# A change to a kernel

A Trainium2 kernel in raw Bass. Each change is traced through the code before it is run; then its result is given, and at the end why.

## The inputs

The reference program's inputs, by name, type and shape:

~~~text
x: float32 [32, 32, 256]
cond_2048: float32 [32, 256]
L0_cond_coupling: float32 [256, 256]
L0_cond_bias: float32 [256]
L0_ffn_router_w: float32 [256, 32]
L0_ffn_w_gate: float32 [32, 256, 96]
L0_ffn_w_up: float32 [32, 256, 96]
L0_ffn_w_down: float32 [32, 96, 256]
L0_ffn_ws_gate: float32 [256, 512]
L0_ffn_ws_up: float32 [256, 512]
L0_ffn_ws_down: float32 [512, 256]
~~~

## The kernel

This version passes the check below. Parts that the changes do not touch are left out, as marked.

~~~python
import concourse.bass as bass
from concourse import mybir
from contextlib import ExitStack
F32 = mybir.dt.float32
F16 = mybir.dt.float16
ALU = mybir.AluOpType
ACT = mybir.ActivationFunctionType
P = 128
B, T, H = 32, 32, 256
E, I, SI, TOPK = 32, 96, 512, 4
NH = H // P
SPC = P // B
NC = T // SPC
SW = NH * B
GT = 4
GC = GT * P
NG = (E * I + SI) // GC
NGR = E * I // GC
UW = 8 * I
NU = E // 8 + 1
NCONV = 3 * NH * NU
HID = NG * GC
STG = 4 * SPC
DT, EPS, ALPHA, BETA, CLAMP = 0.01, 0.08, 0.7, 0.8, 20.0
CQ = [DT / 2, DT / 2, DT, DT / 6]
CP = [v * EPS for v in CQ]
CPSUM = [DT / 6 * EPS * w for w in (1, 2, 2, 1)]
PSHIFT = ALPHA / BETA
WSCALE = 16.0
CSCALE = 1.0 / WSCALE / 16.0
LOW = -1.0e30
HIGH = 1.0e30
def build(nc, x, cond, coupling, bias, router_w, w_gate, w_up, w_down, ws_gate, ws_up, ws_down, out):
    ctx = ExitStack()
    with ctx:
        def sb(name, shape, dt=F32):
            return ctx.enter_context(nc.sbuf_tensor(name, shape, dt))
        def pb(name, shape, dt=F32):
            return ctx.enter_context(nc.psum_tensor(name, shape, dt))
        def sem(name):
            return ctx.enter_context(nc.semaphore(name))
# ... lines 42 to 44 left out
        bias_row = sb("bias_row", [NH, P])
        bias_dt = sb("bias_dt", [P, NH])
# ... lines 47 to 50 left out
        router = sb("router", [P, NH, E])
        identf = sb("identf", [P, P])
        ident16 = sb("ident16", [P, P], F16)
        q_new = sb("q_new", [P, NH, SPC, B])
        q_raw = sb("q_raw", [P, NH, B])
# ... lines 56 to 63 left out
        sq = sb("sq", [P, NH, B])
        cubic = sb("cubic", [P, NH, B])
        base = sb("base", [P, NH, B])
        base3 = sb("base3", [P, NH, B])
        qdp = sb("qdp", [P, 4, NH, B])
        qd_half = sb("qd_half", [P, NH, B])
        qd_full = sb("qd_full", [P, NH, B])
        dq = sb("dq", [P, 3, NH, B])
        dsum = sb("dsum", [P, 4, NH, B])
        slope = sb("slope", [P, NH, B])
        pk = sb("pk", [P, 4, NH, B])
        pacc = sb("pacc", [P, 4, NH, B])
        stage_g = sb("stage_g", [P, 2, NH, UW])
        stage_u = sb("stage_u", [P, 2, NH, UW])
        stage_d = sb("stage_d", [P, 2, UW // P, H])
        wg_hi = sb("wg_hi", [P, NH, HID], F16)
        wg_lo = sb("wg_lo", [P, NH, HID], F16)
        wu_hi = sb("wu_hi", [P, NH, HID], F16)
        wu_lo = sb("wu_lo", [P, NH, HID], F16)
        wd = sb("wd", [P, HID // P, 2, H], F16)
        silu = sb("silu", [P, 2, GC])
        hid = sb("hid", [P, NG, GC])
        hid_hi = sb("hid_hi", [P, NG, GC], F16)
        hid_lo = sb("hid_lo", [P, NG, GC], F16)
# ... lines 88 to 99 left out
        comb = sb("comb", [P, E])
        part = sb("part", [P, H])
        ps_gate = [pb(f"ps_gate{i}", [P, GC]) for i in range(2)]
        ps_up = [pb(f"ps_up{i}", [P, GC]) for i in range(2)]
        ps_hidT = pb("ps_hidT", [P, 2 * GT, P], F16)
        ps_out = pb("ps_out", [P, 2 * H])
        ps_scan = pb("ps_scan", [P, GC])
        ps_misc = pb("ps_misc", [P, GC])
        ps_logit = ps_misc[:, 0:E]
        ps_coupled = ps_scan[:, 0:SW].rearrange("p (n b) -> p n b", n=NH)
        cond_in, bias_in, coup_in, router_in = sem("cond_in"), sem("bias_in"), sem("coup_in"), sem("router_in")
        x0_in, x_in = sem("x0_in"), sem("x_in")
        w_in = [[sem(f"w{kind}_in{u}") for kind in "gud"] for u in range(NU)]
        zeroed, ident_ok, consts_ok = sem("zeroed"), sem("ident_ok"), sem("consts_ok")
        coup_mm, coup_hi_ok, coup_lo_ok, cond_mm, bias_mm = (
            sem("coup_mm"), sem("coup_hi_ok"), sem("coup_lo_ok"), sem("cond_mm"), sem("bias_mm"))
        bias_ok, xT_mm, drive_ok = sem("bias_ok"), sem("xT_mm"), sem("drive_ok")
        drive_now_ok = sem("drive_now_ok")
        w_hi_ok, w_lo_ok = sem("w_hi_ok"), sem("w_lo_ok")
        y_ok, p_ok, coupled = sem("y_ok"), sem("p_ok"), sem("coupled")
        th_hi_ok, th_ok, th_lo_ok = sem("th_hi_ok"), sem("th_ok"), sem("th_lo_ok")
        sq_ok, qd_ok, dq_ok, dsum_ok = sem("sq_ok"), sem("qd_ok"), sem("dq_ok"), sem("dsum_ok")
        qdp_pool, qdp_ok = sem("qdp_pool"), sem("qdp_ok")
        slope_ok, cubic_ok, base_ok, base3_ok, pacc_ok, raw_ok = (
            sem("slope_ok"), sem("cubic_ok"), sem("base_ok"), sem("base3_ok"), sem("pacc_ok"),
            sem("raw_ok"))
        qhi_ok, qlo_ok, tok_ok = sem("qhi_ok"), sem("qlo_ok"), sem("tok_ok")
        gate_mm, up_mm, hidT_mm, down_mm = sem("gate_mm"), sem("up_mm"), sem("hidT_mm"), sem("down_mm")
        silu_ok, hid_ok, hhi_ok, hlo_ok, hidT_ok = (
            sem("silu_ok"), sem("hid_ok"), sem("hhi_ok"), sem("hlo_ok"), sem("hidT_ok"))
        logit_mm, logit_ok, half_ok, tz_ok = sem("logit_mm"), sem("logit_ok"), sem("half_ok"), sem("tz_ok")
        route_step = sem("route_step")
        part_ok, res_ok, out_sent = sem("part_ok"), sem("res_ok"), sem("out_sent")
        def first(c):
            return isinstance(c, int) and c == 0
        def arg(s, k):
            return q_new[:, :, (s - 1) % SPC, :] if k == 0 else y[:, k - 1, :, :]
        def pieces_for(g):
            return 3 * NH * min(NU, ((g + 1) * GC - 1) // UW + 1)
# ... lines 139 to 147 left out
        PIECES_0 = [[i] for i in range(STG)]
        PIECES_1 = [[STG + i] if STG + i < NCONV else [] for i in range(STG)]
        NO_PIECES = [[]] * STG
        def ps_xT(c, n):
            bank = (ps_gate[1], ps_up[0], ps_up[1], ps_out)[c % 4]
            return bank[:, n * P:(n + 1) * P]
        TURN_LAG, DOWN_LAG = 3, 5
        BLOCK = 3 * H * GT + 2 * 3 * NH * GC + 2 * GT * P
        def slot_at(b, columns):
            return (b * BLOCK + columns) * STG // (NG * BLOCK)
        MATRIX = [[] for _ in range(2 * STG)]
# ... lines 159 to 175 left out
        def after(kind, g):
            return max(i for i, units in enumerate(MATRIX) if any(u[:2] == (kind, g) for u in units)) + 1
        def segments(g):
            out, unit, end = [], g * GC, (g + 1) * GC
            while unit < end:
                e = unit // I
                stop = min(end, (e + 1) * I if e < E else unit + GC // 4)
                out.append((e if e < E else None, unit - g * GC, stop - g * GC))
                unit = stop
            return out
        VECTOR, SCALAR = ([[] for _ in range(2 * STG)] for _ in range(2))
        vector_load, scalar_load = [0] * STG, [0] * STG
        vector_load[1] = vector_load[2] = 400
        VECTOR_ROOM, SCALAR_ROOM = 1180, 1060
        def place(table, load, room, item, columns, slot):
            while load[slot % STG] + columns > room:
                slot += 1
            load[slot % STG] += columns
            table[slot].append(item)
            return slot
        at = after("down", NG - 1)
        for j in range(2):
            at = place(VECTOR, vector_load, VECTOR_ROOM, ("finish", 0, j), H + 60, at)
        for g in range(NG):
            at = place(SCALAR, scalar_load, SCALAR_ROOM, ("silu", g, 0), GC, after("gate", g))
            at = max(at, after("up", g))
            for j, (_, a, b) in enumerate(segments(g)):
                at = place(VECTOR, vector_load, VECTOR_ROOM, ("product", g, j), b - a + 100, at)
            at = place(SCALAR, scalar_load, SCALAR_ROOM, ("high", g, 0), GC, at + 1)
            for j in range(2):
                at = place(VECTOR, vector_load, VECTOR_ROOM, ("low", g, j), GC // 2 + 60, at + 1 - j)
            assert at < min(i for i, u in enumerate(MATRIX) if ("turn", g, 0) in u) + 1, (g, at)
            at = after("turn", g)
            for j in range(2):
                at = place(SCALAR, scalar_load, SCALAR_ROOM, ("turned", g, j), GC, at)
# ... lines 211 to 247 left out
        def _(pool):
# ... lines 249 to 254 left out
            def sums(c, s, k):
# ... lines 256 to 259 left out
                def tanh_low():
                    pool.wait_ge(th_ok, n + 1)
                    tt(th_lo[:, :, :], th[:, :, :], th_hi[:, :, :], sub).then_inc(th_lo_ok, 1)
                pool.wait_ge(y_ok, n + 1)
                if k == 0:
                    if s == 0:
                        pool.wait_ge(drive_now_ok, c + 1)
                    tt(qd_half[:, :, :], q, d, add).then_inc(qd_ok, 1)
                    tanh_low()
                    pool.wait_ge(qd_ok, 2 * done + 1)
                    pool.wait_ge(p_ok, n + 1)
                    tt(qdp[:, 0, :, :], qd_half[:, :, :], pk[:, 0, :, :], sub).then_inc(qdp_pool, 1)
                    tt(qd_full[:, :, :], qd_half[:, :, :], d, add).then_inc(qd_ok, 1)
                    return
                if k == 1:
                    pool.wait_ge(p_ok, n + 1)
                    tt(qdp[:, 1, :, :], qd_half[:, :, :], pk[:, 1, :, :], sub).then_inc(qdp_pool, 1)
                    tanh_low()
                    tt(dq[:, 0, :, :], arg(s, k), q, sub).then_inc(dq_ok, 1)
                    pool.wait_ge(dq_ok, 3 * done + 1)
                    tt(dsum[:, 0, :, :], dq[:, 0, :, :], d, add).then_inc(dsum_ok, 1)
                    return
                tt(dq[:, k - 1, :, :], arg(s, k), q, sub).then_inc(dq_ok, 1)
                tanh_low()
                pool.wait_ge(dq_ok, 3 * done + k)
                for i in (1, 2) if k == 2 else (3,):
                    pool.wait_ge(dsum_ok, 4 * done + i)
                    tt(dsum[:, i, :, :], dsum[:, i - 1, :, :], dq[:, k - 1, :, :], add).then_inc(dsum_ok, 1)
            def q_low(c, s):
                n = c * SPC + s + 1
                pool.wait_ge(y_ok, 4 * n + 1)
                pool.wait_ge(qhi_ok, n)
                if s == 0 and not first(c):
                    pool.wait_ge(tok_ok, 2 * c)
                nc.gpsimd.tensor_tensor(q_lo[:, :, s, :], q_new[:, :, s, :], q_hi[:, :, s, :], ALU.subtract)\
                    .then_inc(qlo_ok, 1)
            def chunk(c):
                for s in range(SPC):
                    for k in range(4):
                        sums(c, s, k)
                        if k == 0 and s > 0:
                            q_low(c, s - 1)
                q_low(c, SPC - 1)
# ... lines 303 to 307 left out
        def _(act):
            act.wait_ge(coup_mm, 1)
            nc.scalar.activation(coup_hi[:, :, :], ps_gate[0][:, :].rearrange("p (n m) -> p n m", n=NH), ACT.Copy,
                                 scale=WSCALE).then_inc(coup_hi_ok, 1)
            act.wait_ge(bias_mm, 1)
            nc.scalar.activation(bias_dt[:, :], ps_misc[:, 0:NH], ACT.Copy, scale=DT / 2, bias=-PSHIFT * DT / 2)\
                .then_inc(bias_ok, 1)
            act.wait_ge(bias_ok, 1)
            def drive_of(c):
                act.wait_ge(xT_mm, c + 1)
                for n in range(NH):
                    nc.scalar.activation(drive[:, c, n, :, :], ps_xT(c, n).rearrange("p (s b) -> p s b", b=B),
                                         ACT.Identity, scale=DT / 2, bias=bias_dt[:, n:n + 1]).then_inc(drive_ok, 1)
            def tanh(c, s, k):
                act.wait_ge(y_ok, c * STG + 4 * s + k + 1)
                nc.scalar.activation(th_hi[:, :, :], arg(s, k), ACT.Tanh).then_inc(th_hi_ok, 1)
                nc.scalar.activation(th[:, :, :], arg(s, k), ACT.Tanh).then_inc(th_ok, 1)
                nc.scalar.activation(sq[:, :, :], arg(s, k), ACT.Square).then_inc(sq_ok, 1)
            def q_high(c, s):
                act.wait_ge(y_ok, 4 * (c * SPC + s + 1) + 1)
                if s == 0 and not first(c):
                    act.wait_ge(tok_ok, 2 * c)
                nc.scalar.activation(q_hi[:, :, s, :], q_new[:, :, s, :], ACT.Copy).then_inc(qhi_ok, 1)
            def split_high(piece):
                u, kind, n = piece // (3 * NH), piece // NH % 3, piece % NH
                if n == 0:
                    act.wait_ge(w_in[u][kind], 16 if kind == 2 else 16 * NH)
                src, hi, _ = weight_piece(u, kind, n)
                nc.scalar.activation(hi, src, ACT.Copy, scale=WSCALE).then_inc(w_hi_ok, 1)
            def silu_of(f, g):
                act.wait_ge(gate_mm, NG * f + g + 1)
                if g >= 2:
                    act.wait_ge(hid_ok, NG * f + g - 1)
                elif not first(f):
                    act.wait_ge(hid_ok, NG * f)
                nc.scalar.activation(silu[:, g % 2, :], ps_gate[g % 2][:, :], ACT.Silu, scale=1 / WSCALE)\
                    .then_inc(silu_ok, 1)
            def hidden_high(f, g):
                act.wait_ge(hid_ok, NG * f + g + 1)
                nc.scalar.activation(hid_hi[:, g, :], hid[:, g, :], ACT.Copy).then_inc(hhi_ok, 1)
            def hidden_turned(f, g, j):
                act.wait_ge(hidT_mm, NG * f + g + 1)
                half = slice(j * GT, (j + 1) * GT)
                nc.scalar.activation(hidT[:, g, half, :], ps_hidT[:, half, :], ACT.Copy).then_inc(hidT_ok, 1)
            def route_tanh(f):
                act.wait_ge(half_ok, f + 1)
                nc.scalar.activation(tz[:, :], logit[:, 0:E], ACT.Tanh, scale=0.5, bias=half_max[:, 0:1])\
                    .then_inc(tz_ok, 1)
            def ffn_work(f, items):
                for kind, g, j in items:
                    if kind == "silu":
                        silu_of(f, g)
                    elif kind == "high":
                        hidden_high(f, g)
                    else:
                        hidden_turned(f, g, j)
            def chunk(c, scan, ffn, pieces, before=True):
                for i in range(STG):
                    s, k = i // 4, i % 4
                    if scan:
                        tanh(c, s, k)
                        if k == 0 and s > 0:
                            q_high(c, s - 1)
                    if ffn and i == 2:
                        route_tanh(c - 1)
                    for piece in pieces[i]:
                        split_high(piece)
                    if scan and not ffn and i > STG - NC:
                        drive_of(i - (STG - NC))
                    if ffn and before:
                        ffn_work(c - 2, SCALAR[i + STG])
                    if ffn:
                        ffn_work(c - 1, SCALAR[i])
                if scan:
                    q_high(c, SPC - 1)
# ... lines 383 to 391 left out
        def _(dve):
            stt, tt, ts = nc.vector.scalar_tensor_tensor, nc.vector.tensor_tensor, nc.vector.tensor_scalar
            dve.wait_ge(coup_hi_ok, 1)
            stt(out=coup_lo[:, :, :], in0=ps_gate[0][:, :].rearrange("p (n m) -> p n m", n=NH), scalar=WSCALE,
                in1=coup_hi[:, :, :], op0=ALU.mult, op1=ALU.subtract).then_inc(coup_lo_ok, 1)
            dve.wait_ge(cond_mm, 1)
            c0 = ps_coupled
            nc.vector.tensor_copy(q_new[:, :, SPC - 1, :], c0).then_inc(y_ok, 1)
            ts(pk[:, 0, :, :], c0, -PSHIFT, DT / 2, ALU.add, ALU.mult).then_inc(p_ok, 1)
            def before_coupling(c, s, k):
                n, done = c * STG + 4 * s + k, c * SPC + s
                yk, q = arg(s, k), arg(s, 0)
                dve.wait_ge(y_ok, n + 1)
                dve.wait_ge(p_ok, n + 1)
                stt(out=slope[:, :, :], in0=pk[:, k, :, :], scalar=-BETA * 2 / DT, in1=yk, op0=ALU.mult, op1=ALU.add)\
                    .then_inc(slope_ok, 1)
                if k >= 2:
                    if k == 2:
                        dve.wait_ge(qd_ok, 2 * done + 2)
                    stt(out=qdp[:, k, :, :], in0=pk[:, k, :, :], scalar=-CQ[k] * 2 / DT,
                        in1=qd_full[:, :, :] if k == 2 else q, op0=ALU.mult, op1=ALU.add).then_inc(qdp_ok, 1)
                dve.wait_ge(sq_ok, n + 1)
                stt(out=cubic[:, :, :], in0=sq[:, :, :], scalar=-3.0, in1=yk, op0=ALU.add, op1=ALU.mult)\
                    .then_inc(cubic_ok, 1)
                dve.wait_ge(slope_ok, n + 1)
                if k < 3:
                    stt(out=pk[:, k + 1, :, :], in0=slope[:, :, :], scalar=CP[k] * DT / 2, in1=pk[:, 0, :, :],
                        op0=ALU.mult, op1=ALU.add).then_inc(p_ok, 1)
                if k > 0:
                    dve.wait_ge(pacc_ok, 4 * done + k)
                stt(out=pacc[:, k, :, :], in0=slope[:, :, :], scalar=CPSUM[k] * DT / 2,
                    in1=pacc[:, k - 1, :, :] if k > 0 else pk[:, 0, :, :],
                    op0=ALU.mult, op1=ALU.add).then_inc(pacc_ok, 1)
                dve.wait_ge(cubic_ok, n + 1)
                if k < 2:
                    dve.wait_ge(qdp_pool, 2 * done + k + 1)
                else:
                    dve.wait_ge(qdp_ok, 2 * done + k - 1)
                stt(out=base[:, :, :], in0=cubic[:, :, :], scalar=-CQ[k] / 3, in1=qdp[:, k, :, :],
                    op0=ALU.mult, op1=ALU.add).then_inc(base_ok, 1)
                dve.wait_ge(base_ok, n + 1)
                if k == 3:
                    dve.wait_ge(dsum_ok, 4 * (done + 1))
                    stt(out=base3[:, :, :], in0=dsum[:, 3, :, :], scalar=1 / 3, in1=base[:, :, :],
                        op0=ALU.mult, op1=ALU.add).then_inc(base3_ok, 1)
                    dve.wait_ge(pacc_ok, 4 * (done + 1))
                    ts(pk[:, 0, :, :], pacc[:, 3, :, :], (CLAMP - PSHIFT) * DT / 2, (-CLAMP - PSHIFT) * DT / 2, ALU.min, ALU.max)\
                        .then_inc(p_ok, 1)
                    dve.wait_ge(base3_ok, done + 1)
            def after_coupling(c, s, k):
                n, done = c * STG + 4 * s + k, c * SPC + s
                dve.wait_ge(coupled, n + 1)
                if k < 3:
                    stt(out=y[:, k, :, :], in0=ps_coupled, scalar=CQ[k] / WSCALE, in1=base[:, :, :],
                        op0=ALU.mult, op1=ALU.add).then_inc(y_ok, 1)
                    return
                stt(out=q_raw[:, :, :], in0=ps_coupled, scalar=CQ[3] / WSCALE, in1=base3[:, :, :],
                    op0=ALU.mult, op1=ALU.add).then_inc(raw_ok, 1)
                dve.wait_ge(raw_ok, done + 1)
                if s == 0 and not first(c):
                    dve.wait_ge(logit_mm, c)
                ts(q_new[:, :, s, :], q_raw[:, :, :], CLAMP, -CLAMP, ALU.min, ALU.max).then_inc(y_ok, 1)
            def copy_chunk(c):
                if not first(c):
                    dve.wait_ge(up_mm, NG * c)
                dve.wait_ge(qhi_ok, SPC * (c + 1))
                nc.vector.tensor_copy(tok_hi[:, :, :], q_hi[:, :, :, :].rearrange("p n s b -> p n (s b)"))\
                    .then_inc(tok_ok, 1)
                dve.wait_ge(qlo_ok, SPC * (c + 1))
                nc.vector.tensor_copy(tok_lo[:, :, :], q_lo[:, :, :, :].rearrange("p n s b -> p n (s b)"))\
                    .then_inc(tok_ok, 1)
            def split_low(piece):
                u, kind, n = piece // (3 * NH), piece // NH % 3, piece % NH
                dve.wait_ge(w_hi_ok, piece + 1)
                src, hi, lo = weight_piece(u, kind, n)
                stt(out=lo, in0=src, scalar=WSCALE, in1=hi, op0=ALU.mult, op1=ALU.subtract).then_inc(w_lo_ok, 1)
            LINKS = 10
            def route_pick(f):
                r = LINKS * f
                dve.wait_ge(logit_mm, f + 1)
                if first(f):
                    dve.wait_ge(consts_ok, 1)
                nc.vector.tensor_copy(logit[:, 0:E], ps_logit).then_inc(route_step, 1)
                nc.vector.max(out=top8[:, :], in_=ps_logit).then_inc(route_step, 1)
                dve.wait_ge(route_step, r + 2)
                nc.vector.memset(top8[:, TOPK:8], LOW).then_inc(route_step, 1)
                dve.wait_ge(route_step, r + 3)
                ts(half_max[:, :], top8[:, 0:1], -0.5, None, ALU.mult).then_inc(half_ok, 1)
                nc.vector.match_replace(out=marked[:, :], in_to_replace=top8[:, :], in_values=logit[:, :],
                                        imm_value=HIGH).then_inc(route_step, 1)
            def route_weights(f):
                r = LINKS * f
                if not first(f):
                    dve.wait_ge(hid_ok, NG * f)
                dve.wait_ge(tz_ok, f + 1)
                ts(ez_den[:, :], tz[:, :], -1.0, 1.0, ALU.mult, ALU.add).then_inc(route_step, 1)
                dve.wait_ge(route_step, r + 5)
                nc.vector.reciprocal(ez_rec[:, :], ez_den[:, :]).then_inc(route_step, 1)
                dve.wait_ge(route_step, r + 6)
                stt(out=ez[:, :], in0=tz[:, :], scalar=1.0, in1=ez_rec[:, :], op0=ALU.add, op1=ALU.mult)\
                    .then_inc(route_step, 1)
                dve.wait_ge(route_step, r + 7)
                stt(out=ez_top[:, :], in0=marked[:, 0:E], scalar=HIGH, in1=ez[:, :], op0=ALU.is_ge, op1=ALU.mult,
                    accum_out=ez_sum[:, :]).then_inc(route_step, 1)
                dve.wait_ge(route_step, r + 8)
                nc.vector.reciprocal(ez_inv[:, :], ez_sum[:, :]).then_inc(route_step, 1)
                dve.wait_ge(route_step, r + 9)
                ts(comb[:, :], ez_top[:, :], ez_inv[:, 0:1], CSCALE, ALU.mult, ALU.mult).then_inc(route_step, 1)
            def hidden(f, g, j):
                if j == 0:
                    dve.wait_ge(silu_ok, NG * f + g + 1)
                    dve.wait_ge(up_mm, NG * f + g + 1)
                    if g == 0:
                        dve.wait_ge(route_step, LINKS * (f + 1))
                e, a, b = segments(g)[j]
                last = stt(out=hid[:, g, a:b], in0=ps_up[g % 2][:, a:b],
                           scalar=CSCALE if e is None else comb[:, e:e + 1], in1=silu[:, g % 2, a:b],
                           op0=ALU.mult, op1=ALU.mult)
                if j == len(segments(g)) - 1:
                    last.then_inc(hid_ok, 1)
            def hidden_low(f, g, j):
                if j == 0:
                    dve.wait_ge(hhi_ok, NG * f + g + 1)
                half = slice(j * GC // 2, (j + 1) * GC // 2)
                tt(hid_lo[:, g, half], hid[:, g, half], hid_hi[:, g, half], ALU.subtract).then_inc(hlo_ok, 1)
# ... lines 517 to 523 left out
            def ffn_work(f, items):
                for kind, g, j in items:
                    if kind == "product":
                        hidden(f, g, j)
                    elif kind == "low":
                        hidden_low(f, g, j)
                    else:
                        finish(f, j)
            def chunk(c, scan, ffn, pieces, before=True):
                if scan:
                    if isinstance(c, int):
                        dve.wait_ge(drive_ok, NH * (1 if c == 0 else NC))
                    if not first(c):
                        dve.wait_ge(dsum_ok, 4 * SPC * c)
                    nc.vector.tensor_copy(drive_now[:, :, :, :], drive[:, c, :, :, :]).then_inc(drive_now_ok, 1)
                for i in range(STG):
                    s, k = i // 4, i % 4
                    if scan:
                        before_coupling(c, s, k)
                    for piece in pieces[i]:
                        split_low(piece)
                    if ffn and before:
                        ffn_work(c - 2, VECTOR[i + STG])
                    if ffn:
                        ffn_work(c - 1, VECTOR[i])
                    if scan:
                        after_coupling(c, s, k)
                    if ffn and i == 1:
                        route_pick(c - 1)
                    if ffn and i == 2:
                        route_weights(c - 1)
                if scan:
                    copy_chunk(c)
            chunk(0, True, False, PIECES_0)
            chunk(1, True, True, PIECES_1, before=False)
            with dve.Fori(2, NC) as c:
                chunk(c, True, True, NO_PIECES)
            chunk(NC, False, True, NO_PIECES)
# ... lines 562 to 564 left out
        def _(pe):
            mm = nc.tensor.matmul
            def x_transposed(c):
                if c == 0:
                    pe.wait_ge(x0_in, 16 * SPC)
                elif c == 1:
                    pe.wait_ge(x_in, 16 * SPC)
                if c >= 4:
                    pe.wait_ge(drive_ok, NH * (c - 3))
                for n in range(NH):
                    last = nc.tensor.transpose(ps_xT(c, n), x_tok[:, c, n * P:(n + 1) * P], identf[:, :])
                last.then_inc(xT_mm, 1)
            def couple(c, s, k):
                n = c * STG + 4 * s + k
                pe.wait_ge(th_hi_ok, n + 1)
                for m in range(NH):
                    to = slice(m * P, (m + 1) * P)
                    acc = ps_scan[:, m * B:(m + 1) * B]
                    mm(acc, coup_hi[:, 0, to], th_hi[:, 0, :], start=True, stop=False)
                    mm(acc, coup_hi[:, 1, to], th_hi[:, 1, :], start=False, stop=False)
                    mm(acc, coup_lo[:, 0, to], th_hi[:, 0, :], start=False, stop=False)
                    mm(acc, coup_lo[:, 1, to], th_hi[:, 1, :], start=False, stop=False)
                    pe.wait_ge(th_lo_ok, n + 1)
                    mm(acc, coup_hi[:, 0, to], th_lo[:, 0, :], start=False, stop=False)
                    last = mm(acc, coup_hi[:, 1, to], th_lo[:, 1, :], start=False, stop=True)
                last.then_inc(coupled, 1)
            def project(ps, hi, lo, g, i):
                n, term = i // 3, i % 3
                tok, w = ((tok_hi, hi), (tok_hi, lo), (tok_lo, hi))[term]
                return mm(ps[:, :], tok[:, n, :], w[:, n, g * GC:(g + 1) * GC], start=(i == 0), stop=(i == 3 * NH - 1))
            def unit(f, kind, g, i, weights_new):
                n = NG * f + g
                if kind == "gate":
# ... lines 598 to 607 left out
                    if i == 3 * NH - 1:
                        last.then_inc(gate_mm, 1)
                elif kind == "up":
                    if i == 0:
                        if g >= 2:
                            pe.wait_ge(hid_ok, n - 1)
                        elif g == 0 and not first(f):
                            pe.wait_ge(hid_ok, n)
                    last = project(ps_up[g % 2], wu_hi, wu_lo, g, i)
                    if i == 3 * NH - 1:
                        last.then_inc(up_mm, 1)
                elif kind == "turn":
                    pe.wait_ge(hlo_ok, 2 * (n + 1))
                    if g > 0 or not first(f):
                        pe.wait_ge(hidT_ok, 2 * n)
# ... lines 623 to 626 left out
                else:
# ... lines 628 to 635 left out
                              start=False, stop=final, skip_group_check=True)
                    if i == GT - 1:
                        last.then_inc(down_mm, 1)
            def logits(f):
                for n in range(NH):
                    last = mm(ps_logit, q_new[:, n, :, :].rearrange("p s b -> p (s b)"), router[:, n, :],
                              start=(n == 0), stop=(n == NH - 1))
                last.then_inc(logit_mm, 1)
            def chunk(c, scan, ffn, weights_new=False, before=True):
                if ffn:
                    if weights_new:
                        pe.wait_ge(router_in, 16)
                        pe.wait_ge(drive_ok, NH * NC)
                    pe.wait_ge(y_ok, c * STG + 1)
                    logits(c - 1)
                for i in range(STG):
                    s, k = i // 4, i % 4
                    if scan:
                        couple(c, s, k)
                    if scan and not ffn and i > STG - NC:
                        x_transposed(i - (STG - NC))
                    if ffn and before:
                        for kind, g, j in MATRIX[i + STG]:
                            unit(c - 2, kind, g, j, False)
                    if ffn:
                        for kind, g, j in MATRIX[i]:
                            unit(c - 1, kind, g, j, weights_new)
# ... lines 663 to 670 left out
            for n in range(NH):
                last = nc.tensor.transpose(ps_scan[:, n * B:(n + 1) * B], cond_row[:, n * P:(n + 1) * P],
                                           identf[0:B, 0:B])
            last.then_inc(cond_mm, 1)
            pe.wait_ge(bias_in, 16)
            nc.tensor.transpose(ps_misc[:, 0:NH], bias_row[:, :], identf[0:NH, 0:NH]).then_inc(bias_mm, 1)
            x_transposed(0)
            pe.wait_ge(coup_lo_ok, 1)
            pe.wait_ge(p_ok, 1)
            chunk(0, True, False)
            chunk(1, True, True, weights_new=True, before=False)
            with pe.Fori(2, NC) as c:
# ... lines 683 to 687 left out
_INS = ["x", "cond_2048", "L0_cond_coupling", "L0_cond_bias", "L0_ffn_router_w", "L0_ffn_w_gate", "L0_ffn_w_up",
        "L0_ffn_w_down", "L0_ffn_ws_gate", "L0_ffn_ws_up", "L0_ffn_ws_down"]
_OUTS = [((B, T, H), "float32")]
def kernel(**inputs):
# ... lines 692 to 697 left out
    for name in _INS:
        a = _np.ascontiguousarray(inputs[name])
        arrays[f"in_{name}_dram"] = a
        args.append(nc.dram_tensor(f"in_{name}_dram", a.shape, _mybir.dt.from_np(a.dtype), kind="ExternalInput").ap())
    for i, (shape, dtype) in enumerate(_OUTS):
        dt = _mybir.dt.from_np(_np.dtype(dtype))
        args.append(nc.dram_tensor(f"out_{i}_dram", shape, dt, kind="ExternalOutput").ap())
# ... lines 705 to 708 left out
~~~

## The check

Each version is built for the chip and then run in the instruction-level simulator with its race detector on. The run must end, and the outputs must be finite and agree with the reference within bounds. A version can fail by a data race, a semaphore race, a deadlock, NaN or inf, wrong values, a read of memory that it has not written, or a refusal by the build. The simulator fills memory that was never written with NaN and refuses most reads of bytes that still belong to an earlier tile.

## Change 1, to the kernel above

~~~diff
--- before.py
+++ after.py
@@ -24,7 +24,6 @@
 DT, EPS, ALPHA, BETA, CLAMP = 0.01, 0.08, 0.7, 0.8, 20.0
 CQ = [DT / 2, DT / 2, DT, DT / 6]
 CP = [v * EPS for v in CQ]
-CPSUM = [DT / 6 * EPS * w for w in (1, 2, 2, 1)]
 PSHIFT = ALPHA / BETA
 WSCALE = 16.0
 CSCALE = 1.0 / WSCALE / 16.0
@@ -64,15 +63,16 @@
         sq = sb("sq", [P, NH, B])
         cubic = sb("cubic", [P, NH, B])
         base = sb("base", [P, NH, B])
-        base3 = sb("base3", [P, NH, B])
         qdp = sb("qdp", [P, 4, NH, B])
         qd_half = sb("qd_half", [P, NH, B])
         qd_full = sb("qd_full", [P, NH, B])
         dq = sb("dq", [P, 3, NH, B])
-        dsum = sb("dsum", [P, 4, NH, B])
+        dsum = sb("dsum", [P, 5, NH, B])
         slope = sb("slope", [P, NH, B])
         pk = sb("pk", [P, 4, NH, B])
-        pacc = sb("pacc", [P, 4, NH, B])
+        psum = sb("psum", [P, 4, NH, B])
+        p_three = sb("p_three", [P, NH, B])
+        p_clip = sb("p_clip", [P, NH, B])
         stage_g = sb("stage_g", [P, 2, NH, UW])
         stage_u = sb("stage_u", [P, 2, NH, UW])
         stage_d = sb("stage_d", [P, 2, UW // P, H])
@@ -81,7 +81,7 @@
         wu_hi = sb("wu_hi", [P, NH, HID], F16)
         wu_lo = sb("wu_lo", [P, NH, HID], F16)
         wd = sb("wd", [P, HID // P, 2, H], F16)
-        silu = sb("silu", [P, 2, GC])
+        silu = sb("silu", [P, 4, GC])
         hid = sb("hid", [P, NG, GC])
         hid_hi = sb("hid_hi", [P, NG, GC], F16)
         hid_lo = sb("hid_lo", [P, NG, GC], F16)
@@ -100,12 +100,11 @@
         comb = sb("comb", [P, E])
         part = sb("part", [P, H])
         ps_gate = [pb(f"ps_gate{i}", [P, GC]) for i in range(2)]
-        ps_up = [pb(f"ps_up{i}", [P, GC]) for i in range(2)]
+        ps_up = [pb(f"ps_up{i}", [P, GC]) for i in range(3)]
         ps_hidT = pb("ps_hidT", [P, 2 * GT, P], F16)
         ps_out = pb("ps_out", [P, 2 * H])
         ps_scan = pb("ps_scan", [P, GC])
-        ps_misc = pb("ps_misc", [P, GC])
-        ps_logit = ps_misc[:, 0:E]
+        ps_logit = ps_scan[:, SW:SW + E]
         ps_coupled = ps_scan[:, 0:SW].rearrange("p (n b) -> p n b", n=NH)
         cond_in, bias_in, coup_in, router_in = sem("cond_in"), sem("bias_in"), sem("coup_in"), sem("router_in")
         x0_in, x_in = sem("x0_in"), sem("x_in")
@@ -116,13 +115,13 @@
         bias_ok, xT_mm, drive_ok = sem("bias_ok"), sem("xT_mm"), sem("drive_ok")
         drive_now_ok = sem("drive_now_ok")
         w_hi_ok, w_lo_ok = sem("w_hi_ok"), sem("w_lo_ok")
-        y_ok, p_ok, coupled = sem("y_ok"), sem("p_ok"), sem("coupled")
+        y_ok, pk_ok, coupled = sem("y_ok"), sem("pk_ok"), sem("coupled")
         th_hi_ok, th_ok, th_lo_ok = sem("th_hi_ok"), sem("th_ok"), sem("th_lo_ok")
         sq_ok, qd_ok, dq_ok, dsum_ok = sem("sq_ok"), sem("qd_ok"), sem("dq_ok"), sem("dsum_ok")
         qdp_pool, qdp_ok = sem("qdp_pool"), sem("qdp_ok")
-        slope_ok, cubic_ok, base_ok, base3_ok, pacc_ok, raw_ok = (
-            sem("slope_ok"), sem("cubic_ok"), sem("base_ok"), sem("base3_ok"), sem("pacc_ok"),
-            sem("raw_ok"))
+        psum_ok, p_three_ok, p_clip_ok, p0_ok = sem("psum_ok"), sem("p_three_ok"), sem("p_clip_ok"), sem("p0_ok")
+        slope_ok, cubic_ok, base_ok, raw_ok = (
+            sem("slope_ok"), sem("cubic_ok"), sem("base_ok"), sem("raw_ok"))
         qhi_ok, qlo_ok, tok_ok = sem("qhi_ok"), sem("qlo_ok"), sem("tok_ok")
         gate_mm, up_mm, hidT_mm, down_mm = sem("gate_mm"), sem("up_mm"), sem("hidT_mm"), sem("down_mm")
         silu_ok, hid_ok, hhi_ok, hlo_ok, hidT_ok = (
@@ -130,6 +129,10 @@
         logit_mm, logit_ok, half_ok, tz_ok = sem("logit_mm"), sem("logit_ok"), sem("half_ok"), sem("tz_ok")
         route_step = sem("route_step")
         part_ok, res_ok, out_sent = sem("part_ok"), sem("res_ok"), sem("out_sent")
+        def up_bank(g):
+            return ps_up[g % 2 if g < NG - 1 else 2]
+        def silu_slot(g):
+            return silu[:, g % 3 if g < NG - 1 else 3, :]
         def first(c):
             return isinstance(c, int) and c == 0
         def arg(s, k):
@@ -148,10 +151,12 @@
         PIECES_0 = [[i] for i in range(STG)]
         PIECES_1 = [[STG + i] if STG + i < NCONV else [] for i in range(STG)]
         NO_PIECES = [[]] * STG
+        LOW_0 = [[]] + PIECES_0[:-1]
+        LOW_1 = PIECES_0[-1:] + PIECES_1[:-1]
         def ps_xT(c, n):
             bank = (ps_gate[1], ps_up[0], ps_up[1], ps_out)[c % 4]
             return bank[:, n * P:(n + 1) * P]
-        TURN_LAG, DOWN_LAG = 3, 5
+        TURN_LAG, DOWN_LAG = 4, 6
         BLOCK = 3 * H * GT + 2 * 3 * NH * GC + 2 * GT * P
         def slot_at(b, columns):
             return (b * BLOCK + columns) * STG // (NG * BLOCK)
@@ -183,9 +188,10 @@
                 out.append((e if e < E else None, unit - g * GC, stop - g * GC))
                 unit = stop
             return out
+        ROUTE_PICK, ROUTE_WEIGHTS = 2, 3
         VECTOR, SCALAR = ([[] for _ in range(2 * STG)] for _ in range(2))
         vector_load, scalar_load = [0] * STG, [0] * STG
-        vector_load[1] = vector_load[2] = 400
+        vector_load[ROUTE_PICK] = vector_load[ROUTE_WEIGHTS] = 400
         VECTOR_ROOM, SCALAR_ROOM = 1180, 1060
         def place(table, load, room, item, columns, slot):
             while load[slot % STG] + columns > room:
@@ -198,13 +204,13 @@
             at = place(VECTOR, vector_load, VECTOR_ROOM, ("finish", 0, j), H + 60, at)
         for g in range(NG):
             at = place(SCALAR, scalar_load, SCALAR_ROOM, ("silu", g, 0), GC, after("gate", g))
-            at = max(at, after("up", g))
+            at = max(at, after("up", g) + 1)
             for j, (_, a, b) in enumerate(segments(g)):
                 at = place(VECTOR, vector_load, VECTOR_ROOM, ("product", g, j), b - a + 100, at)
             at = place(SCALAR, scalar_load, SCALAR_ROOM, ("high", g, 0), GC, at + 1)
             for j in range(2):
                 at = place(VECTOR, vector_load, VECTOR_ROOM, ("low", g, j), GC // 2 + 60, at + 1 - j)
-            assert at < min(i for i, u in enumerate(MATRIX) if ("turn", g, 0) in u) + 1, (g, at)
+            assert at <= after("turn", g) - 1
             at = after("turn", g)
             for j in range(2):
                 at = place(SCALAR, scalar_load, SCALAR_ROOM, ("turned", g, j), GC, at)
@@ -267,12 +273,12 @@
                     tt(qd_half[:, :, :], q, d, add).then_inc(qd_ok, 1)
                     tanh_low()
                     pool.wait_ge(qd_ok, 2 * done + 1)
-                    pool.wait_ge(p_ok, n + 1)
+                    tt(qd_full[:, :, :], qd_half[:, :, :], d, add).then_inc(qd_ok, 1)
+                    pool.wait_ge(p0_ok, done + 1)
                     tt(qdp[:, 0, :, :], qd_half[:, :, :], pk[:, 0, :, :], sub).then_inc(qdp_pool, 1)
-                    tt(qd_full[:, :, :], qd_half[:, :, :], d, add).then_inc(qd_ok, 1)
                     return
                 if k == 1:
-                    pool.wait_ge(p_ok, n + 1)
+                    pool.wait_ge(pk_ok, 3 * done + 1)
                     tt(qdp[:, 1, :, :], qd_half[:, :, :], pk[:, 1, :, :], sub).then_inc(qdp_pool, 1)
                     tanh_low()
                     tt(dq[:, 0, :, :], arg(s, k), q, sub).then_inc(dq_ok, 1)
@@ -283,8 +289,20 @@
                 tanh_low()
                 pool.wait_ge(dq_ok, 3 * done + k)
                 for i in (1, 2) if k == 2 else (3,):
-                    pool.wait_ge(dsum_ok, 4 * done + i)
+                    pool.wait_ge(dsum_ok, 5 * done + i)
                     tt(dsum[:, i, :, :], dsum[:, i - 1, :, :], dq[:, k - 1, :, :], add).then_inc(dsum_ok, 1)
+                pool.wait_ge(pk_ok, 3 * done + k)
+                if k == 2:
+                    tt(psum[:, 0, :, :], pk[:, 1, :, :], pk[:, 2, :, :], add).then_inc(psum_ok, 1)
+                    pool.wait_ge(psum_ok, 4 * done + 1)
+                    tt(psum[:, 1, :, :], psum[:, 0, :, :], pk[:, 2, :, :], add).then_inc(psum_ok, 1)
+                else:
+                    pool.wait_ge(dsum_ok, 5 * done + 4)
+                    tt(dsum[:, 4, :, :], dsum[:, 3, :, :], pk[:, 3, :, :], sub).then_inc(dsum_ok, 1)
+                    pool.wait_ge(psum_ok, 4 * done + 2)
+                    tt(psum[:, 2, :, :], psum[:, 1, :, :], pk[:, 3, :, :], add).then_inc(psum_ok, 1)
+                    pool.wait_ge(psum_ok, 4 * done + 3)
+                    tt(psum[:, 3, :, :], psum[:, 2, :, :], pk[:, 0, :, :], sub).then_inc(psum_ok, 1)
             def q_low(c, s):
                 n = c * SPC + s + 1
                 pool.wait_ge(y_ok, 4 * n + 1)
@@ -310,7 +328,7 @@
             nc.scalar.activation(coup_hi[:, :, :], ps_gate[0][:, :].rearrange("p (n m) -> p n m", n=NH), ACT.Copy,
                                  scale=WSCALE).then_inc(coup_hi_ok, 1)
             act.wait_ge(bias_mm, 1)
-            nc.scalar.activation(bias_dt[:, :], ps_misc[:, 0:NH], ACT.Copy, scale=DT / 2, bias=-PSHIFT * DT / 2)\
+            nc.scalar.activation(bias_dt[:, :], ps_up[2][:, 0:NH], ACT.Copy, scale=DT / 2, bias=-PSHIFT * DT / 2)\
                 .then_inc(bias_ok, 1)
             act.wait_ge(bias_ok, 1)
             def drive_of(c):
@@ -323,6 +341,9 @@
                 nc.scalar.activation(th_hi[:, :, :], arg(s, k), ACT.Tanh).then_inc(th_hi_ok, 1)
                 nc.scalar.activation(th[:, :, :], arg(s, k), ACT.Tanh).then_inc(th_ok, 1)
                 nc.scalar.activation(sq[:, :, :], arg(s, k), ACT.Square).then_inc(sq_ok, 1)
+            def new_p(c, s):
+                act.wait_ge(p_clip_ok, c * SPC + s)
+                nc.scalar.activation(pk[:, 0, :, :], p_clip[:, :, :], ACT.Copy, scale=1 / 3).then_inc(p0_ok, 1)
             def q_high(c, s):
                 act.wait_ge(y_ok, 4 * (c * SPC + s + 1) + 1)
                 if s == 0 and not first(c):
@@ -336,11 +357,11 @@
                 nc.scalar.activation(hi, src, ACT.Copy, scale=WSCALE).then_inc(w_hi_ok, 1)
             def silu_of(f, g):
                 act.wait_ge(gate_mm, NG * f + g + 1)
-                if g >= 2:
-                    act.wait_ge(hid_ok, NG * f + g - 1)
-                elif not first(f):
-                    act.wait_ge(hid_ok, NG * f)
-                nc.scalar.activation(silu[:, g % 2, :], ps_gate[g % 2][:, :], ACT.Silu, scale=1 / WSCALE)\
+                if 3 <= g < NG - 1:
+                    act.wait_ge(hid_ok, NG * f + g - 2)
+                elif g < 3 and not first(f):
+                    act.wait_ge(hid_ok, NG * f + g - 3)
+                nc.scalar.activation(silu_slot(g), ps_gate[g % 2][:, :], ACT.Silu, scale=1 / WSCALE)\
                     .then_inc(silu_ok, 1)
             def hidden_high(f, g):
                 act.wait_ge(hid_ok, NG * f + g + 1)
@@ -366,9 +387,11 @@
                     s, k = i // 4, i % 4
                     if scan:
                         tanh(c, s, k)
+                        if k == 0 and not (first(c) and s == 0):
+                            new_p(c, s)
                         if k == 0 and s > 0:
                             q_high(c, s - 1)
-                    if ffn and i == 2:
+                    if ffn and i == ROUTE_PICK:
                         route_tanh(c - 1)
                     for piece in pieces[i]:
                         split_high(piece)
@@ -397,60 +420,61 @@
             dve.wait_ge(cond_mm, 1)
             c0 = ps_coupled
             nc.vector.tensor_copy(q_new[:, :, SPC - 1, :], c0).then_inc(y_ok, 1)
-            ts(pk[:, 0, :, :], c0, -PSHIFT, DT / 2, ALU.add, ALU.mult).then_inc(p_ok, 1)
+            ts(pk[:, 0, :, :], c0, -PSHIFT, DT / 2, ALU.add, ALU.mult).then_inc(p0_ok, 1)
             def before_coupling(c, s, k):
                 n, done = c * STG + 4 * s + k, c * SPC + s
                 yk, q = arg(s, k), arg(s, 0)
                 dve.wait_ge(y_ok, n + 1)
-                dve.wait_ge(p_ok, n + 1)
-                stt(out=slope[:, :, :], in0=pk[:, k, :, :], scalar=-BETA * 2 / DT, in1=yk, op0=ALU.mult, op1=ALU.add)\
-                    .then_inc(slope_ok, 1)
-                if k >= 2:
-                    if k == 2:
-                        dve.wait_ge(qd_ok, 2 * done + 2)
-                    stt(out=qdp[:, k, :, :], in0=pk[:, k, :, :], scalar=-CQ[k] * 2 / DT,
-                        in1=qd_full[:, :, :] if k == 2 else q, op0=ALU.mult, op1=ALU.add).then_inc(qdp_ok, 1)
+                if k > 0:
+                    dve.wait_ge(pk_ok, 3 * done + k)
+                    stt(out=slope[:, :, :], in0=pk[:, k, :, :], scalar=-BETA * 2 / DT, in1=yk,
+                        op0=ALU.mult, op1=ALU.add).then_inc(slope_ok, 1)
+                if k == 2:
+                    dve.wait_ge(qd_ok, 2 * done + 2)
+                    stt(out=qdp[:, 2, :, :], in0=pk[:, 2, :, :], scalar=-2.0, in1=qd_full[:, :, :],
+                        op0=ALU.mult, op1=ALU.add).then_inc(qdp_ok, 1)
                 dve.wait_ge(sq_ok, n + 1)
                 stt(out=cubic[:, :, :], in0=sq[:, :, :], scalar=-3.0, in1=yk, op0=ALU.add, op1=ALU.mult)\
                     .then_inc(cubic_ok, 1)
-                dve.wait_ge(slope_ok, n + 1)
+                if k == 0:
+                    dve.wait_ge(p0_ok, done + 1)
+                    stt(out=slope[:, :, :], in0=pk[:, 0, :, :], scalar=-BETA * 2 / DT, in1=yk,
+                        op0=ALU.mult, op1=ALU.add).then_inc(slope_ok, 1)
                 if k < 3:
+                    dve.wait_ge(slope_ok, n + 1)
                     stt(out=pk[:, k + 1, :, :], in0=slope[:, :, :], scalar=CP[k] * DT / 2, in1=pk[:, 0, :, :],
-                        op0=ALU.mult, op1=ALU.add).then_inc(p_ok, 1)
-                if k > 0:
-                    dve.wait_ge(pacc_ok, 4 * done + k)
-                stt(out=pacc[:, k, :, :], in0=slope[:, :, :], scalar=CPSUM[k] * DT / 2,
-                    in1=pacc[:, k - 1, :, :] if k > 0 else pk[:, 0, :, :],
-                    op0=ALU.mult, op1=ALU.add).then_inc(pacc_ok, 1)
-                dve.wait_ge(cubic_ok, n + 1)
+                        op0=ALU.mult, op1=ALU.add).then_inc(pk_ok, 1)
+                    dve.wait_ge(cubic_ok, n + 1)
+                else:
+                    dve.wait_ge(dsum_ok, 5 * (done + 1))
+                    stt(out=qdp[:, 3, :, :], in0=dsum[:, 4, :, :], scalar=1 / 3, in1=q,
+                        op0=ALU.mult, op1=ALU.add).then_inc(qdp_ok, 1)
                 if k < 2:
                     dve.wait_ge(qdp_pool, 2 * done + k + 1)
                 else:
                     dve.wait_ge(qdp_ok, 2 * done + k - 1)
                 stt(out=base[:, :, :], in0=cubic[:, :, :], scalar=-CQ[k] / 3, in1=qdp[:, k, :, :],
                     op0=ALU.mult, op1=ALU.add).then_inc(base_ok, 1)
-                dve.wait_ge(base_ok, n + 1)
-                if k == 3:
-                    dve.wait_ge(dsum_ok, 4 * (done + 1))
-                    stt(out=base3[:, :, :], in0=dsum[:, 3, :, :], scalar=1 / 3, in1=base[:, :, :],
-                        op0=ALU.mult, op1=ALU.add).then_inc(base3_ok, 1)
-                    dve.wait_ge(pacc_ok, 4 * (done + 1))
-                    ts(pk[:, 0, :, :], pacc[:, 3, :, :], (CLAMP - PSHIFT) * DT / 2, (-CLAMP - PSHIFT) * DT / 2, ALU.min, ALU.max)\
-                        .then_inc(p_ok, 1)
-                    dve.wait_ge(base3_ok, done + 1)
             def after_coupling(c, s, k):
                 n, done = c * STG + 4 * s + k, c * SPC + s
+                dve.wait_ge(base_ok, n + 1)
                 dve.wait_ge(coupled, n + 1)
                 if k < 3:
                     stt(out=y[:, k, :, :], in0=ps_coupled, scalar=CQ[k] / WSCALE, in1=base[:, :, :],
                         op0=ALU.mult, op1=ALU.add).then_inc(y_ok, 1)
                     return
-                stt(out=q_raw[:, :, :], in0=ps_coupled, scalar=CQ[3] / WSCALE, in1=base3[:, :, :],
+                stt(out=q_raw[:, :, :], in0=ps_coupled, scalar=CQ[3] / WSCALE, in1=base[:, :, :],
                     op0=ALU.mult, op1=ALU.add).then_inc(raw_ok, 1)
                 dve.wait_ge(raw_ok, done + 1)
                 if s == 0 and not first(c):
                     dve.wait_ge(logit_mm, c)
                 ts(q_new[:, :, s, :], q_raw[:, :, :], CLAMP, -CLAMP, ALU.min, ALU.max).then_inc(y_ok, 1)
+                dve.wait_ge(psum_ok, 4 * (done + 1))
+                stt(out=p_three[:, :, :], in0=slope[:, :, :], scalar=3 * CP[3] * DT / 2, in1=psum[:, 3, :, :],
+                    op0=ALU.mult, op1=ALU.add).then_inc(p_three_ok, 1)
+                dve.wait_ge(p_three_ok, done + 1)
+                ts(p_clip[:, :, :], p_three[:, :, :], 3 * (CLAMP - PSHIFT) * DT / 2, 3 * (-CLAMP - PSHIFT) * DT / 2,
+                   ALU.min, ALU.max).then_inc(p_clip_ok, 1)
             def copy_chunk(c):
                 if not first(c):
                     dve.wait_ge(up_mm, NG * c)
@@ -504,8 +528,8 @@
                     if g == 0:
                         dve.wait_ge(route_step, LINKS * (f + 1))
                 e, a, b = segments(g)[j]
-                last = stt(out=hid[:, g, a:b], in0=ps_up[g % 2][:, a:b],
-                           scalar=CSCALE if e is None else comb[:, e:e + 1], in1=silu[:, g % 2, a:b],
+                last = stt(out=hid[:, g, a:b], in0=up_bank(g)[:, a:b],
+                           scalar=CSCALE if e is None else comb[:, e:e + 1], in1=silu_slot(g)[:, a:b],
                            op0=ALU.mult, op1=ALU.mult)
                 if j == len(segments(g)) - 1:
                     last.then_inc(hid_ok, 1)
@@ -534,28 +558,27 @@
                     if isinstance(c, int):
                         dve.wait_ge(drive_ok, NH * (1 if c == 0 else NC))
                     if not first(c):
-                        dve.wait_ge(dsum_ok, 4 * SPC * c)
+                        dve.wait_ge(dsum_ok, 5 * SPC * c)
                     nc.vector.tensor_copy(drive_now[:, :, :, :], drive[:, c, :, :, :]).then_inc(drive_now_ok, 1)
                 for i in range(STG):
                     s, k = i // 4, i % 4
-                    if scan:
-                        before_coupling(c, s, k)
                     for piece in pieces[i]:
                         split_low(piece)
                     if ffn and before:
                         ffn_work(c - 2, VECTOR[i + STG])
                     if ffn:
                         ffn_work(c - 1, VECTOR[i])
+                    if ffn and i == ROUTE_PICK:
+                        route_pick(c - 1)
+                    if ffn and i == ROUTE_WEIGHTS:
+                        route_weights(c - 1)
                     if scan:
+                        before_coupling(c, s, k)
                         after_coupling(c, s, k)
-                    if ffn and i == 1:
-                        route_pick(c - 1)
-                    if ffn and i == 2:
-                        route_weights(c - 1)
                 if scan:
                     copy_chunk(c)
-            chunk(0, True, False, PIECES_0)
-            chunk(1, True, True, PIECES_1, before=False)
+            chunk(0, True, False, LOW_0)
+            chunk(1, True, True, LOW_1, before=False)
             with dve.Fori(2, NC) as c:
                 chunk(c, True, True, NO_PIECES)
             chunk(NC, False, True, NO_PIECES)
@@ -574,9 +597,18 @@
                 for n in range(NH):
                     last = nc.tensor.transpose(ps_xT(c, n), x_tok[:, c, n * P:(n + 1) * P], identf[:, :])
                 last.then_inc(xT_mm, 1)
-            def couple(c, s, k):
+            def logits(f):
+                for n in range(NH):
+                    last = mm(ps_logit, q_new[:, n, :, :].rearrange("p s b -> p (s b)"), router[:, n, :],
+                              start=(n == 0), stop=(n == NH - 1))
+                last.then_inc(logit_mm, 1)
+            def couple(c, s, k, route):
                 n = c * STG + 4 * s + k
                 pe.wait_ge(th_hi_ok, n + 1)
+                if route == "logits":
+                    logits(c - 1)
+                elif route == "picked":
+                    pe.wait_ge(half_ok, c)
                 for m in range(NH):
                     to = slice(m * P, (m + 1) * P)
                     acc = ps_scan[:, m * B:(m + 1) * B]
@@ -609,11 +641,11 @@
                         last.then_inc(gate_mm, 1)
                 elif kind == "up":
                     if i == 0:
-                        if g >= 2:
+                        if 2 <= g < NG - 1:
                             pe.wait_ge(hid_ok, n - 1)
-                        elif g == 0 and not first(f):
-                            pe.wait_ge(hid_ok, n)
-                    last = project(ps_up[g % 2], wu_hi, wu_lo, g, i)
+                        elif g < 2 and not first(f):
+                            pe.wait_ge(hid_ok, n - 2)
+                    last = project(up_bank(g), wu_hi, wu_lo, g, i)
                     if i == 3 * NH - 1:
                         last.then_inc(up_mm, 1)
                 elif kind == "turn":
@@ -636,22 +668,17 @@
                               start=False, stop=final, skip_group_check=True)
                     if i == GT - 1:
                         last.then_inc(down_mm, 1)
-            def logits(f):
-                for n in range(NH):
-                    last = mm(ps_logit, q_new[:, n, :, :].rearrange("p s b -> p (s b)"), router[:, n, :],
-                              start=(n == 0), stop=(n == NH - 1))
-                last.then_inc(logit_mm, 1)
             def chunk(c, scan, ffn, weights_new=False, before=True):
                 if ffn:
                     if weights_new:
                         pe.wait_ge(router_in, 16)
                         pe.wait_ge(drive_ok, NH * NC)
-                    pe.wait_ge(y_ok, c * STG + 1)
-                    logits(c - 1)
                 for i in range(STG):
                     s, k = i // 4, i % 4
                     if scan:
-                        couple(c, s, k)
+                        couple(c, s, k, {ROUTE_PICK - 1: "logits", ROUTE_PICK: "picked"}.get(i) if ffn else None)
+                    elif ffn and i == ROUTE_PICK - 1:
+                        logits(c - 1)
                     if scan and not ffn and i > STG - NC:
                         x_transposed(i - (STG - NC))
                     if ffn and before:
@@ -673,10 +700,10 @@
                                            identf[0:B, 0:B])
             last.then_inc(cond_mm, 1)
             pe.wait_ge(bias_in, 16)
-            nc.tensor.transpose(ps_misc[:, 0:NH], bias_row[:, :], identf[0:NH, 0:NH]).then_inc(bias_mm, 1)
+            nc.tensor.transpose(ps_up[2][:, 0:NH], bias_row[:, :], identf[0:NH, 0:NH]).then_inc(bias_mm, 1)
             x_transposed(0)
             pe.wait_ge(coup_lo_ok, 1)
-            pe.wait_ge(p_ok, 1)
+            pe.wait_ge(p0_ok, 1)
             chunk(0, True, False)
             chunk(1, True, True, weights_new=True, before=False)
             with pe.Fori(2, NC) as c:
~~~

### Trace

1. Hunks in order.
- `CPSUM` removed.
- `base3`, `pacc` out; `dsum` 5 slots; `psum`, `p_three`, `p_clip` in; `silu` 4 slots.
- `ps_up` 3 banks, `ps_misc` out, `ps_logit` = `ps_scan[:, 64:96]`.
- `p_ok` split into `pk_ok`, `p0_ok`; new `psum_ok`, `p_three_ok`, `p_clip_ok`.
- `up_bank`, `silu_slot`; `LOW_0`, `LOW_1`; lags 4, 6; route slots 2, 3; products one slot later; assert reworded.
- Pool: `qd_full` earlier, `dsum` stride 5, `psum` chain.
- ACT: bias from `ps_up[2]`, `new_p`, `silu_of` waits.
- DVE: both coupling halves rewritten; the feed-forward work and routing now precede `before_coupling`.
- PE: `logits` inside `couple` at i=1, `half_ok` wait at i=2, new `up` waits, `y_ok` wait removed, bias transpose into `ps_up[2]`.

2. Constants and space. NH=2, SPC=4, NC=8, STG=16, NG=7, NCONV=30. PSUM: 2+3+1 (8·128·2 = 2048 B)+1+1 = 8 banks. SBUF grows about 5 KiB per partition; the total cannot be formed from the printed lines. Pool's new operands are all in SBUF.

3. Arithmetic. With s_k the slopes in scaled units: pk1 = p0+EPS·DT/2·s0, pk2 = p0+EPS·DT/2·s1, pk3 = p0+EPS·DT·s2. `psum[3]` = pk1+2·pk2+pk3−p0 = 3p0+EPS·DT/2·(s0+2s1+2s2). Adding 3·CP[3]·s3 and dividing by 3 gives the old weights 1,2,2,1 over 6, and the clamp bounds are tripled to match. −CQ[2]·2/DT = −2.0. `qdp[3]` = q+(dsum3−pk3)/3 equals the old `qdp[3]` plus the `base3` term. The values agree.

4. Counts per step `done`. `pk_ok` gains 3 (k=0,1,2), and the waits 3·done+k name pk[k]. `dsum_ok` gains 1+2+1+1 = 5; DVE waits 5 at step 0, 160 at step 31. `psum_ok` gains 4. `p0_ok` is 1 from the DVE prologue, then +1 per `new_p`. Can ACT's increment meet a wait for 1? `new_p(0,1)` waits `p_clip_ok` ≥ 1, which follows DVE's own `p0_ok` ≥ 1 wait, so it cannot. Step 31 needs 32 = 1+31 calls.

5. Overwrites. `new_p` writes pk[0]; its last reader is Pool's `psum[3]`, ordered by `psum_ok` 4(done+1) → `p_three_ok` → `p_clip_ok`. pk[1..3] are rewritten in the next step, after that same `psum_ok` wait. `p_clip` is rewritten after DVE's `wait_ge(p0_ok, done + 1)`. `psum[3]` and `dsum[4]` are rewritten after `pool.wait_ge(pk_ok, 3 * done + k)`. `qd_full` follows the `qd_ok` wait, and its previous reader precedes `y_ok`.

6. Lost waits at k=3. `wait_ge(cubic_ok)` and `wait_ge(slope_ok)` now sit under `k < 3`. Does `base` read a stale `cubic`? The DVE order is `slope`, `cubic`, `qdp[3]`, `wait_ge(qdp_ok, 2 * done + 2)`, `base`. The Trainium skill, "VectorE: DVE Perf Modes", warns that DRAIN does not protect a back-to-back read after write, and states that a semaphore or one intervening DVE op removes the stale read. Here an op intervenes and its completion is awaited. `p_three` reads `slope` after the waits on `qdp_ok`, `base_ok` and `raw_ok`, which is the same cover. The `base_ok` wait survives in `after_coupling`.

7. The shared bank `ps_scan`. The Trainium skill, "PSUM — Partial Sum Buffer", says two engines collide on one bank even at disjoint columns. Chunk 1, i=1, n=17: `logits(0)` follows `th_hi_ok` ≥ 18, hence `y_ok` ≥ 18, incremented by the DVE read of `ps_coupled` for stage 16. `route_pick(0)` at i=2 comes after `wait_ge(coupled, 18)`. `couple` at i=2 waits `half_ok` ≥ 1, issued after `route_step` r+3, which follows both PSUM reads. The `start=True` of `couple` clears bits and keeps the data, and the logits group is finished by then. `q_new[0]` is still held by `wait_ge(logit_mm, c)` at i=3. No overlap in chunks 1 to 7.

8. Last chunk. `logits(7)` at i=1 has lost `pe.wait_ge(y_ok, 129)`. It reads `q_new[3]` and writes the bank that `q_raw` read. The previous `ps_logit` readers are covered by `half_ok` ≥ 7. Slot 0 units come first; a gate unit of frame 7 reads `tok_hi`, whose `tok_ok` follows `qhi_ok` ≥ 32 and so `y_ok` ≥ 129. The gate waits and the filling of `MATRIX` are left out, so the printed lines neither close nor prove this.

9. `silu` and `up` reuse; product (f,g) brings `hid_ok` to 7f+g+1. Silu g=3..5 reuses the slot of g−3, count 7f+g−2, as waited. Silu g<3 reuses (f−1,g+3), count 7f+g−3, as waited. Silu g=6 needs 7f, and silu g=5 already waited 7f+3. Up g=0 reuses (f−1,4), count 7f−2 = n−2; g=1 reuses (f−1,5), count 7f−1 = n−2. Up g=6 follows g=5's wait for 7f+4. The bias read of `ps_up[2]` precedes `drive_ok`, and PE waits for 16 of those before frame 0.

10. Cycle at slot 2? ACT blocks in `route_tanh` on `half_ok` before its slot-2 work. DVE's items ahead of `route_pick` must not need that work. `split_low(17)` needs ACT slot 1. A low j=0 is placed at least one slot past its high. A product can share its silu's slot only if the silu was pushed past `after("up", g)`, which depends on `MATRIX`. Product g=0 waits `route_step` 10(f+1) and so needs slot ≥ 4. The old order needed ≥ 3, and both moved by one. `route_weights` needs product (f−1,6) by slot 19: four segments of 228 starting by slot 18 fit as three (400+684 = 1084 ≤ 1180) plus one, if those slots hold nothing more.

11. Weight pieces. `LOW_0` covers 0..14 and `LOW_1` covers 15..29, all 30. While PE is blocked in slot j of chunk 1, DVE reaches the start of slot j+1, giving count 17+j. `pieces_for` gives 18 for g=3 (block start slot 6, 23 available), 24 for g=4 (slot 9, 26) and 30 for g=6 (slot 13, exactly 30, with `split_high(29)` in ACT slot 13). It is tight but met.

12. Scan cycle. DVE k=3 waits `dsum_ok`, which needs `y_ok`, `th_ok` and `pk_ok` 3·done+3, all issued earlier. `new_p` waits `p_clip_ok`, issued straight after `q_new`, ahead of `copy_chunk`. Nothing loops back. The assert on `after("turn", g)` cannot be evaluated without `MATRIX`.

13. Weighing. No fault is certain from the printed lines. The open items, by likelihood, are a race at the last `logits(7)`, which rests on a gate wait that is left out; a race report on `cubic` at k=3; and a slot cycle or failed assert. The riskiest new access that the printed lines decide is PE writing `ps_scan` around the read of `ps_logit`, closed by `pe.wait_ge(half_ok, c)`. The `cubic` read is closed by `dve.wait_ge(qdp_ok, 2 * done + k - 1)`. A pass is expected.

Verdict before the run: it passes the check (chance of passing: 60 in 100).

### Result

The version passed the check.

## Why change 1 passed

A near version failed with a data race:

~~~text
PsumBankConflict: PSUM bank conflict (core 0): PE WRITE(ps_scan) and the earlier DVE READ(ps_scan) both use PSUM bank 7, partitions 0-31, and nothing orders them: the earlier instruction is DVE instruction #133 and engine PE is only synchronized with DVE instructions through #130.
Prior Instruction I-1627 : DVE Max out=[dt.float32@top8_set:[[8, 128], [1, 8]]] in=[dt.float32@ps_scan_set+64:[[512, 128], [1, 32]]]  update:S[route_step]++1
[cut]
~~~

From that version to this one:

~~~diff
--- before.py
+++ after.py
@@ -606,6 +606,8 @@
                 n = c * STG + 4 * s + k
                 pe.wait_ge(th_hi_ok, n + 1)
-                if route:
+                if route == "logits":
                     logits(c - 1)
+                elif route == "picked":
+                    pe.wait_ge(half_ok, c)
                 for m in range(NH):
                     to = slice(m * P, (m + 1) * P)
@@ -675,5 +677,5 @@
                     s, k = i // 4, i % 4
                     if scan:
-                        couple(c, s, k, ffn and i == ROUTE_PICK - 1)
+                        couple(c, s, k, {ROUTE_PICK - 1: "logits", ROUTE_PICK: "picked"}.get(i) if ffn else None)
                     elif ffn and i == ROUTE_PICK - 1:
                         logits(c - 1)
~~~

The riskiest edit is `ps_logit = ps_scan[:, SW:SW + E]`, which puts the logits (columns 64 to 95) in the same bank as the coupling sums (columns 0 to 63). Before the change `ps_logit` lived in `ps_misc`, a bank that `couple` never wrote. The Trainium skill, "PSUM — Partial Sum Buffer", states that two engines collide on one bank and quadrant even at disjoint columns, and the near version's message applies the same rule.

`route_pick` reads `ps_logit` at slot `ROUTE_PICK`, while PE enters `couple` for that slot. `pe.wait_ge(th_hi_ok, n + 1)` reaches back only to the previous stage's `y_ok`, which DVE raises before `route_pick`. The line that holds is `pe.wait_ge(half_ok, c)`. `half_ok` is raised after `dve.wait_ge(route_step, r + 2)` and `r + 3`, so both the `tensor_copy` and the `max` out of `ps_logit` have completed. The second hunk selects `"picked"` for that slot.

The near version lacked this wait. Its message names the DVE Max I-1627 reading `ps_scan_set+64` and incrementing `route_step`, which is `nc.vector.max(out=top8[:, :], in_=ps_logit)`. That is DVE #133, with PE synchronized only through #130. The PE write is cut from the message; it is likely the first matmul of `couple` at `ROUTE_PICK`. On the chip: not run.

The trace in hindsight. Step 7 decided it: it named the shared bank `ps_scan` and closed it with the `half_ok` wait, the line the near version lacked. Step 8 (gate waits, `MATRIX`), step 10 (slot placement), step 11 (block start slots, the weight waits in `unit`) and the assert in step 12 rested on left-out lines. The result settles the open doubts of step 13 for the simulator: no race at `logits(7)`, no report on `cubic` at k=3, no slot cycle, and the assert held. The chip was not run.

To carry over. When a change folds one PSUM result into spare columns of a bank that matmuls keep writing, take each ScalarE or VectorE read of the new columns and find the semaphore that holds the next matmul into that bank until the read completes; disjoint columns do not separate them.
